# A change to a kernel

A Trainium2 kernel in raw Bass. Each change is traced through the code before it is run; then its result is given, and at the end why.

## The inputs

From the reference program:

~~~python
kernel_name = 'mk_audio_tower_d1_tok_audfeat512_r4_6028d5'
~~~

The reference program's inputs, by name, type and shape:

~~~text
x: float32 [8, 375, 128]
L0_tok_W: float32 [128, 640]
L0_tok_b: float32 [128]
L0_tok_gamma: float32 [128]
L0_tok_beta: float32 [128]
L0_attn_in_proj_w: float32 [512, 128]
L0_attn_x_proj_w: float32 [33, 256]
L0_attn_dt_w: float32 [256, 1]
L0_attn_dt_b: float32 [256]
L0_attn_conv_w: float32 [256, 1, 3]
L0_attn_conv_b: float32 [256]
L0_attn_A_log: float32 [256, 16]
L0_attn_D_param: float32 [256]
L0_attn_out_w: float32 [128, 256]
L0_attn_ln_g: float32 [256]
L0_attn_ln_b: float32 [256]
L0_ffn_w1: float32 [64, 128, 256]
L0_ffn_b1: float32 [64, 256]
L0_ffn_w2: float32 [64, 256, 128]
L0_ffn_b2: float32 [64, 128]
L0_ffn_router_w: float32 [128, 64]
L0_ffn_router_b: float32 [64]
~~~

## The kernel

This version passes the check below. Parts that the changes do not touch are left out, as marked.

~~~python
from contextlib import ExitStack
import numpy as np
import concourse.bass as bass
from concourse import mybir
F32 = mybir.dt.float32
F16 = mybir.dt.float16
BF16 = mybir.dt.bfloat16
ALU = mybir.AluOpType
ACT = mybir.ActivationFunctionType
AX = mybir.AxisListType
P = 128
SEQS, FRAMES, DIM = 8, 375, 128
TAPS = 5
T = FRAMES - TAPS + 1
TOKENS = SEQS * T
INNER, HALVES = 256, 2
STATES = 16
EXPERTS, HIDDEN, TOPK = 64, 256, 42
EPS = 1e-5
BIAS = 32
# ... lines 21 to 31 left out
BLOCKS = GROUP * HIDDEN // P
# ... lines 33 to 45 left out
def done(turn):
    return turn + 1 + BIAS
def build(nc, x, tok_w, tok_b, gamma, beta, in_w, xproj_w, dt_w, dt_b, conv_w, conv_b, a_log, d_par,
          out_w, ln_g, ln_b, w1, b1, w2, b2, router_w, router_b, out):
    with ExitStack() as kept:
        def keep(name, shape, dt=F32):
            return kept.enter_context(nc.sbuf_tensor(name, shape, dt))
        hT = keep("hT", [P, TOKENS])
        ident = keep("ident", [P, P])
        ones_ln = keep("ones_ln", [P, P])
# ... lines 56 to 71 left out
        with ExitStack() as for_tower:
            def keep_for_tower(name, shape):
                return for_tower.enter_context(nc.sbuf_tensor(name, shape, F32))
# ... lines 75 to 112 left out
    for at, num in enumerate(nums):
# ... lines 114 to 117 left out
def front(nc, kept, hT, ident, ones_ln, x, tok_w, tok_b, gamma, beta, later_loads):
    sems = []
    with ExitStack() as ctx:
        ctx.callback(clear, nc, sems)
        def sb(name, shape, dt=F32):
            return ctx.enter_context(nc.sbuf_tensor(name, shape, dt))
        def sem(name):
            sems.append(ctx.enter_context(nc.semaphore(name)))
            return sems[-1]
# ... lines 127 to 138 left out
        x_in = [sem(f"x_in{i}") for i in range(4)]
# ... lines 140 to 151 left out
        block = ctx.enter_context(nc.Block())
        @block.sync
        def _(sp):
            sp.dma_start(wrow[:], tok_w).then_inc(w_in, 16)
            for i, (a, z) in enumerate(load_tiles):
                sp.dma_start(rows[:, a:z, :], x_rows[a * P:z * P, :].rearrange("(n p) d -> p n d", p=P)
                             ).then_inc(x_in[i], 16)
            sp.dma_start(rows[0:LAST_ROWS, ROW_TILES - 1, :], x_rows[(ROW_TILES - 1) * P:ROWS, :]).then_inc(x_in[3], 16)
            for i, v in enumerate((tok_b, gamma, beta)):
                sp.dma_start(vecs[:, i:i + 1], v).then_inc(vecs_in, 16)
            for dst, src, into in later_loads:
                sp.dma_start(dst, src).then_inc(into, 16)
        @block.gpsimd
        def _(pool):
            pool.memset(ident[:], 0.0).then_inc(zeroed, 1)
            pool.wait_ge(zeroed, 1)
            pool.affine_select(out=ident[:], in_=ident[:], compare_op=ALU.not_equal, fill=1.0, base=0,
                               pattern=[[-1, P]], channel_multiplier=1).then_inc(ident_ready, 1)
            pool.memset(ones_ln[:], 1.0 / DIM).then_inc(ones_ready, 1)
        @block.tensor
        def _(pe):
# ... lines 173 to 201 left out
        def _(act):
# ... lines 203 to 213 left out
            for b in range(SEQS):
                act.wait_ge(conv_ready, b + 1)
                act.activation(hT[:, b * T:(b + 1) * T], conv[b % 4][:, 0:T], ACT.Identity,
                               bias=vecs[:, 0:1]).then_inc(y_ready, 1)
# ... lines 218 to 223 left out
            for b in range(SEQS):
                act.wait_ge(scaled, b + 1)
                act.activation(hT[:, b * T:(b + 1) * T], hT[:, b * T:(b + 1) * T], ACT.Relu,
                               bias=vecs[:, 2:3]).then_inc(normed, 1)
        @block.vector
        def _(dve):
            for b in range(SEQS):
                dve.wait_ge(y_ready, b + 1)
                dve.bn_stats(stats[:, b, :], hT[:, b * T:(b + 1) * T]).then_inc(stats_ready, 1)
            dve.wait_ge(stats_ready, SEQS)
            dve.bn_aggr(mv[:], stats[:].rearrange("p b s -> p (b s)")).then_inc(moments_ready, 1)
            dve.wait_ge(moments_ready, 1)
            dve.tensor_scalar(veps[:], mv[:, 1:2], EPS, None, ALU.add).then_inc(veps_ready, 1)
            dve.wait_ge(r0_squared, 1)
            dve.wait_ge(veps_ready, 1)
            dve.tensor_tensor(newton[:], r0sq[:], veps[:], ALU.mult).then_inc(newton_ready, 1)
            dve.wait_ge(newton_ready, 1)
            dve.tensor_scalar(newton[:], newton[:], -0.5, 1.5, ALU.mult, ALU.add).then_inc(newton_ready, 1)
            dve.wait_ge(newton_ready, 2)
            dve.tensor_tensor(rstd[:], newton[:], r0[:], ALU.mult).then_inc(rstd_ready, 1)
            dve.wait_ge(rstd_ready, 1)
            dve.wait_ge(vecs_in, 48)
            dve.tensor_tensor(gain[:], rstd[:], vecs[:, 1:2], ALU.mult).then_inc(gain_ready, 1)
            dve.wait_ge(gain_ready, 1)
            for b in range(SEQS):
                s = hT[:, b * T:(b + 1) * T]
                dve.tensor_scalar(s, s, mv[:, 0:1], gain[:, 0:1], ALU.subtract, ALU.mult).then_inc(scaled, 1)
def tower(nc, hT, ident, ones_ln, x_hi, x_lo, comb, weights, tower_in):
    sems = []
    with ExitStack() as ctx:
        ctx.callback(clear, nc, sems)
        def sb(name, shape, dt=F32):
            return ctx.enter_context(nc.sbuf_tensor(name, shape, dt))
        def bank(name, shape=(P, 512)):
            return ctx.enter_context(nc.psum_tensor(name, list(shape), F32))
        in_rows, xp_rows, out_rows, a_raw, taps, vec, dt_row, rw, rb = (
            weights[n] for n in ("in_rows", "xp_rows", "out_rows", "a_raw", "taps", "vec", "dt_row", "rw", "rb"))
        tap_rows = sb("tap_rows", [P, 3, HALVES, DIM])
        in_T = sb("in_T", [P, 3, HALVES, P])
        z_T = sb("z_T", [P, HALVES, P])
        xp_T = sb("xp_T", [P, HALVES, P])
# ... lines 265 to 267 left out
        a_capped = sb("a_capped", [P, HALVES, STATES])
        a_exp = sb("a_exp", [P, HALVES, STATES])
        a_neg = sb("a_neg", [P, HALVES, STATES])
        ones_row = sb("ones_row", [1, P])
        rw_half = sb("rw_half", [P, EXPERTS])
        ones_inner = sb("ones_inner", [P, P])
        pick_raw = sb("pick_raw", [P, 2 * STATES])
# ... lines 275 to 281 stand in the diff
        dt_quad = [sb(f"dt_quad{i}", [P, HALVES, T]) for i in range(2)]
        xc = [sb(f"xc{i}", [P, HALVES, T]) for i in range(2)]
        zg = [sb(f"zg{i}", [P, HALVES, T]) for i in range(2)]
        bc = [sb(f"bc{i}", [P, T], BF16) for i in range(2)]
        delta = [sb(f"delta{i}", [P, HALVES, T]) for i in range(2)]
# ... lines 287 to 293 stand in the diff
        yb, yz, cen2, sq2, yn = (sb(n, [P, HALVES, T]) for n in ("yb", "yz", "cen2", "sq2", "yn"))
        rs2, cen3, sq3, rs3, xn3 = (sb(n, [P, T]) for n in ("rs2", "cen3", "sq3", "rs3", "xn3"))
        eps, two = sb("eps", [P, 1]), sb("two", [P, 1])
        shift = [sb(f"shift{i}", [P, 1]) for i in range(2)]
        lnv, r0, r0sq, newton = (
            {i: sb(f"{n}{i}", [P, T]) for i in (1, 2, 3)} for n in ("lnv", "r0_", "r0sq", "newton"))
        top, ssum, srec, wsum, wrec = (sb(n, [P, 3]) for n in ("top", "ssum", "srec", "wsum", "wrec"))
        lg, ex, ew, wm = (sb(n, [P, 3, EXPERTS]) for n in ("lg", "ex", "ew", "wm"))
# ... lines 302 to 312 stand in the diff
        xp_zeroed, inner_ready, row_ready, pick_zeroed, pick_made, pick_ready = (
            sem(n) for n in ("xp_zeroed", "inner_ready", "row_ready", "pick_zeroed", "pick_made", "pick_ready"))
        tap_rows_ready, rw_ready = sem("tap_rows_ready"), sem("rw_ready")
        eps_ready, waited = sem("eps_ready"), sem("waited")
        zero_ready, a_capped_ready, a_exp_ready, a_neg_ready = (
            sem(n) for n in ("zero_ready", "a_capped_ready", "a_exp_ready", "a_neg_ready"))
        in_flipped, xp_flipped, out_flipped = sem("in_flipped"), sem("xp_flipped"), sem("out_flipped")
# ... lines 320 to 331 stand in the diff
            "cen1_ready", "rs1_ready", "xn1_ready", "rest_ready", "series_done", "delta_ready", "bx_ready", "scan_done",
            "y_ready2", "cen2_ready", "rs2_ready", "h_ready", "cen3_ready", "rs3_ready", "xn3_ready",
            "xlo_ready", "top_ready", "lg_ready", "ssum_ready", "srec_ready", "nsrec_ready", "qn_ready",
            "low_found", "low_dropped", "wm_ready", "wsum_ready", "wrec_ready", "bc_ready", "cw_ready", "comb_ready",
            *(f"vr_ready{i}" for i in (1, 2, 3)))}
# ... lines 337 to 343 stand in the diff
            return ap.unsqueeze(1).broadcast_to([P, HALVES, T])
        def over_experts(ap):
            return ap.unsqueeze(2).broadcast_to([P, 3, EXPERTS])
        NS = STATES
# ... lines 348 to 350 left out
        def rsqrt_scalar(act, i, b, var):
            act.wait_ge(ev[f"var{i}"], done(b))
            act.wait_ge(ev[f"rs{i}_ready"], done(b - 1))
            act.activation(lnv[i][:], var, ACT.Ln, bias=eps[:]).then_inc(ev[f"ln_taken{i}"], 1)
            act.wait_ge(ev[f"ln_taken{i}"], done(b))
            act.activation(r0[i][:], lnv[i][:], ACT.Exp, scale=-0.5).then_inc(ev[f"r0_ready{i}"], 1)
            act.wait_ge(ev[f"r0_ready{i}"], done(b))
            act.activation(r0sq[i][:], r0[i][:], ACT.Square).then_inc(ev[f"r0_squared{i}"], 1)
        def rsqrt_vector(dve, i, b, var, rs):
            dve.wait_ge(ev[f"r0_squared{i}"], done(b))
            dve.scalar_tensor_tensor(out=newton[i][:], in0=var, scalar=EPS, in1=r0sq[i][:],
                                     op0=ALU.add, op1=ALU.mult).then_inc(ev[f"vr_ready{i}"], 1)
            dve.wait_ge(ev[f"vr_ready{i}"], done(b))
            dve.scalar_tensor_tensor(out=rs[:], in0=newton[i][:], scalar=-3.0, in1=r0[i][:],
# ... lines 365 to 410 stand in the diff
            if at == WHEN["sq1"]:
# ... lines 412 to 448 stand in the diff
                act.activation(dt_rec[:], dt_exp[:], ACT.Ln, bias=two[:]).then_inc(ev["dtln_ready"], 1)
                act.wait_ge(ev["dtln_ready"], done(b))
                act.activation(dt_rec[:], dt_rec[:], ACT.Exp, scale=-1.0).then_inc(ev["dtrec_ready"], 1)
            if at == WHEN["dt_squares"]:
                act.wait_ge(ev["dts_ready"], done(b))
                act.activation(dt_s2[:], dt_s[:], ACT.Square).then_inc(ev["dts2_ready"], 1)
                act.wait_ge(ev["dts2_ready"], done(b))
                for i in range(2):
                    last = act.activation(dt_quad[i][:], dt_s2[:], ACT.Square, bias=shift[i][:])
                last.then_inc(ev["dtquad_ready"], 1)
        def pre_vector(dve, b, at):
            q = parity(b)
            b = turn(b)
# ... lines 462 to 474 stand in the diff
                                  ).then_inc(ev["bc_ready"], 1)
            for i, before in enumerate((dt_s, dt_quad[0])):
                if at == WHEN[f"series{i + 1}"]:
                    if i == 0:
                        dve.wait_ge(ev["dtquad_ready"], done(b))
                    else:
                        dve.wait_ge(ev["series_done"], done(2 * b))
                    dve.scalar_tensor_tensor(out=dt_quad[i][:], in0=dt_quad[i][:], scalar=FACTORS[i][1], in1=before[:],
                                             op0=ALU.add, op1=ALU.mult).then_inc(ev["series_done"], 1)
            if at == WHEN["delta"]:
                dve.wait_ge(ev["series_done"], done(2 * b + 1))
                dve.wait_ge(ev["dA_ready"], done(NS * (b - 1) - 1))
                dve.wait_ge(ev["dx_ready"], done(b - 2))
                dve.scalar_tensor_tensor(out=delta[q][:], in0=dt_quad[1][:], scalar=LEADING, in1=dt_pos[:],
                                         op0=ALU.mult, op1=ALU.add).then_inc(ev["delta_ready"], 1)
        def make_norm1(eng, b):
            b = turn(b)
            eng.wait_ge(ev["rs1_ready"], done(b))
            eng.wait_ge(ev["z_ready"], done(2 * b - 1))
            eng.tensor_tensor(xn1[:, 1:T + 1], cen1[:], rs1[:], ALU.mult).then_inc(ev["xn1_ready"], 1)
        def make_norm3(eng, b):
# ... lines 496 to 499 left out
            eng.tensor_tensor(xn3[:], cen3[:], rs3[:], ALU.mult).then_inc(ev["xn3_ready"], 1)
        def make_dt_s(eng, b):
            b = turn(b)
            eng.wait_ge(ev["dtrec_ready"], done(b))
            eng.tensor_tensor(dt_s[:], dt_exp[:], dt_rec[:], ALU.mult).then_inc(ev["dts_ready"], 1)
        def make_dx(eng, b):
            q = parity(b)
            b = turn(b)
            eng.wait_ge(ev["delta_ready"], done(b))
            eng.wait_ge(ev["bx_ready"], done(NS * (b - 1) - 1))
            eng.tensor_tensor(dx[q][:], delta[q][:], xc[q][:], ALU.mult).then_inc(ev["dx_ready"], 1)
        def make_gate(eng, b):
# ... lines 512 to 514 left out
            eng.tensor_tensor(yz[:], yb[:], zg[q][:], ALU.mult).then_inc(ev["gated"], 1)
        def make_norm2(eng, b):
            b = turn(b)
            eng.wait_ge(ev["rs2_ready"], done(b))
            eng.tensor_tensor(yn[:], cen2[:], over_halves(rs2[:]), ALU.mult).then_inc(ev["yn_ready"], 1)
# ... lines 520 to 540 left out
            if at == WHEN["rsqrt3_vector"]:
                make_norm3(dve, b)
        def cast_states(pe, b, s):
# ... lines 544 to 555 stand in the diff
                pe.wait_ge(ev["y_ready2"], done(turn(b) - 1))
            pe.wait_ge(ev["hc_ready"], done(n))
            for h in range(HALVES):
                last = pe.matmul(ysum[h][:, 0:T], ident[:], hc[s % DEEP][:, h, :], start=(s == 0), stop=(s == NS - 1))
            last.then_inc(ev["summed"], 1)
            if s == NS - 1:
                pe.wait_ge(ev["summed"], done(n))
                pe.sem_inc(ev["ysum_ready"], 1)
        def scan_tensor(pe, b, s, following, previous, beside):
# ... lines 565 to 571 left out
            elif previous:
                sum_states(pe, previous, s - LAG + NS)
            beside(1)
        def decays(act, b, s):
            q, n = parity(b), NS * turn(b) + s
            if s == 0:
                act.wait_ge(ev["delta_ready"], done(turn(b)))
            act.wait_ge(ev["scan_done"], done(n - DEEP))
# ... lines 580 to 595 stand in the diff
                decays(act, following, s + AHEAD - NS)
            beside(0)
            beside(1)
        def scan_vector(dve, b, s, following, previous, beside):
            q, n = parity(b), NS * turn(b) + s
# ... lines 601 to 621 stand in the diff
            beside(1)
        def post_tensor(pe, b, at):
            b = turn(b)
# ... lines 625 to 630 left out
            if at == WHEN["var2"]:
                pe.wait_ge(ev["sq2_ready"], done(b))
# ... lines 633 to 640 left out
            if at == WHEN["mean3"]:
                pe.wait_ge(ev["h_ready"], done(b))
                pe.matmul(post[:, 0:T], ones_ln[:], tokens(hT, b), start=True, stop=True).then_inc(ev["mean3"], 1)
            if at == WHEN["var3"]:
                pe.wait_ge(ev["sq3_ready"], done(b))
                pe.matmul(post[:, 0:T], ones_ln[:], sq3[:], start=True, stop=True).then_inc(ev["var3"], 1)
# ... lines 647 to 657 left out
        def post_scalar(act, b, at):
            b = turn(b)
            if at == WHEN["sq2"]:
                act.wait_ge(ev["cen2_ready"], done(b))
                act.activation(sq2[:], cen2[:], ACT.Square).then_inc(ev["sq2_ready"], 1)
            if at == WHEN["rsqrt2_scalar"]:
                rsqrt_scalar(act, 2, b, post[:, 0:T])
            if at == WHEN["sq3"]:
                act.wait_ge(ev["cen3_ready"], done(b))
                act.activation(sq3[:], cen3[:], ACT.Square).then_inc(ev["sq3_ready"], 1)
            if at == WHEN["rsqrt3_scalar"]:
                rsqrt_scalar(act, 3, b, post[:, 0:T])
            if at == WHEN["x_high"]:
                act.wait_ge(ev["xn3_ready"], done(b))
                act.activation(tokens(x_hi, b), xn3[:], ACT.Copy, scale=-0.5 * XSCALE).then_inc(ev["xhi_ready"], 1)
            if at == WHEN["exp"]:
                act.wait_ge(ev["lg_ready"], done(b))
                act.activation(ex[:], lg[:], ACT.Exp).then_inc(ev["ex_ready"], 1)
# ... lines 676 to 680 left out
            if at == WHEN["comb_high"]:
                act.wait_ge(ev["comb_flipped"], done(b))
                act.activation(tokens(comb, b), post[:, 0:T], ACT.Copy, scale=CSCALE).then_inc(ev["comb_hi_ready"], 1)
        def post_vector(dve, b, at):
# ... lines 685 to 743 left out
            if at == WHEN["weights"]:
                dve.wait_ge(ev["low_dropped"], done(ROUNDS * b + ROUNDS - 1))
                dve.scalar_tensor_tensor(out=wm[:], in0=qn[:, :, 0:EXPERTS], scalar=-2.0, in1=ew[:],
                                         op0=ALU.is_gt, op1=ALU.mult).then_inc(ev["wm_ready"], 1)
                dve.wait_ge(ev["wm_ready"], done(b))
                dve.tensor_reduce(wsum[:], wm[:], AX.X, ALU.add).then_inc(ev["wsum_ready"], 1)
# ... lines 750 to 756 left out
            if at == WHEN["comb_low"]:
                dve.wait_ge(ev["comb_hi_ready"], done(b))
                low = tokens(comb, b, parts=slice(EXPERTS, P))
                dve.scalar_tensor_tensor(out=low, in0=post[EXPERTS:P, 0:T], scalar=CSCALE, in1=low,
                                         op0=ALU.mult, op1=ALU.subtract).then_inc(ev["comb_ready"], 1)
# ... lines 762 to 768 left out
        def turn(b):
            return b[0]
        def parity(b):
            return b[1]
        def steps(eng, pre_stage, scan_stage, post_stage, b, with_pre=True, with_post=True):
            t, q = b
            following = (t + 1, 1 - q) if with_pre else None
# ... lines 776 to 783 left out
        def alone(eng, stage, b, first=0, last=2 * STATES - 1):
            for at in range(first, last + 1):
                stage(eng, b, at)
        def run(eng, pre_stage, scan_stage, post_stage, first=0):
# ... lines 788 to 790 left out
            if pre_alone:
                alone(eng, pre_alone, (0, 0), first=first)
            if scan_stage is scan_tensor:
# ... lines 794 to 800 stand in the diff
            with eng.Fori(0, SEQS // 2 - 1) as i:
                steps(eng, pre_stage, scan_stage, post_stage, (2 * i + 1, 1))
                steps(eng, pre_stage, scan_stage, post_stage, (2 * i + 2, 0))
            steps(eng, pre_stage, scan_stage, post_stage, (SEQS - 1, 1), with_pre=False)
            if scan_stage is scan_tensor:
                for s in range(NS - LAG, NS):
                    sum_states(eng, (SEQS - 1, 1), s)
            if post_alone:
                alone(eng, post_alone, (SEQS - 1, 1))
# ... lines 810 to 817 stand in the diff
            pool.memset(ones_inner[:], 1.0 / INNER).then_inc(inner_ready, 1)
            pool.memset(ones_row[:], 1.0).then_inc(row_ready, 1)
            pool.memset(pick_raw[:], 0.0).then_inc(pick_zeroed, 1)
            for i in range(3):
                pool.wait_ge(pick_zeroed if i == 0 else pick_made, max(i, 1))
                pool.affine_select(out=pick_raw[:], in_=pick_raw[:], compare_op=ALU.not_equal, fill=1.0,
                                   base=-32 * (i + 1), pattern=[[-1, 2 * STATES]], channel_multiplier=1
                                   ).then_inc(pick_made, 1)
            pool.wait_ge(pick_made, 3)
            pool.tensor_copy(pick[:], pick_raw[:]).then_inc(pick_ready, 1)
# ... lines 828 to 831 left out
            pool.memset(xn1[:, 0:1], 0.0).then_inc(zero_ready, 1)
            pool.memset(xn1[:, T + 1:T + 2], 0.0).then_inc(zero_ready, 1)
# ... lines 834 to 836 left out
        @block.tensor
        def _(pe):
            start(pe, pe_events)
            pe.wait_ge(tower_in, TOWER_IN)
            alone(pe, pre_tensor, (0, 0), last=WHEN["mean1"])
            pe.wait_ge(tap_rows_ready, 1)
            for i in range(3):
# ... lines 844 to 854 stand in the diff
            last.then_inc(out_flipped, 1)
            alone(pe, pre_tensor, (0, 0), first=WHEN["mean1"] + 1, last=WHEN["var1"])
            pe.wait_ge(out_copied, 1)
            for h in range(HALVES):
                last = pe.matmul(post[:, 2 * P:2 * P + 1], out_T[:, h, :], vec[:, 4, h:h + 1], start=(h == 0), stop=(h == 1))
# ... lines 860 to 868 left out
            run(pe, pre_tensor, scan_tensor, post_tensor, first=WHEN["var1"] + 1)
        @block.scalar
        def _(act):
            start(act, act_events)
            act.wait_ge(tower_in, TOWER_IN)
            act.wait_ge(a_capped_ready, 1)
            act.activation(a_exp[:], a_capped[:], ACT.Exp).then_inc(a_exp_ready, 1)
            alone(act, pre_scalar, (0, 0), last=WHEN["sq1"])
            act.wait_ge(in_flipped, 1)
# ... lines 878 to 884 stand in the diff
            act.wait_ge(eps_ready, 4)
            run(act, pre_scalar, scan_scalar, post_scalar, first=WHEN["sq1"] + 1)
        @block.vector
        def _(dve):
            start(dve, dve_events)
            dve.wait_ge(tower_in, TOWER_IN)
            for i in range(3):
                for h in range(HALVES):
                    last = dve.tensor_scalar(tap_rows[:, i, h, :], in_rows[:, h, :], taps[:, h, i:i + 1], None, ALU.mult)
# ... lines 894 to 897 left out
            dve.tensor_scalar(a_neg[:], a_exp[:], -1.0, None, ALU.mult).then_inc(a_neg_ready, 1)
            dve.tensor_scalar(rw_half[:], rw[:], -0.5, None, ALU.mult).then_inc(rw_ready, 1)
            dve.memset(xp_T[:], 0.0).then_inc(xp_zeroed, 1)
# ... lines 901 to 909 stand in the diff
            dve.wait_ge(out_copied, 1)
            for h in range(HALVES):
                last = dve.tensor_scalar(out_gT[:, h, :], out_T[:, h, :], vec[:, 3, h:h + 1], -0.5, ALU.mult, ALU.mult)
# ... lines 913 to 916 left out
            dve.wait_ge(zero_ready, 2 + DEEP)
            run(dve, pre_vector, scan_vector, post_vector, first=WHEN["center1"] + 1)
def experts(nc, hT, ident, x_hi, x_lo, comb, early, first_in, w1, w2, out):
    sems = []
    with ExitStack() as ctx:
        ctx.callback(clear, nc, sems)
        def sb(name, shape, dt=F32):
            return ctx.enter_context(nc.sbuf_tensor(name, shape, dt))
        def bank(name):
            return ctx.enter_context(nc.psum_tensor(name, [P, 512], F32))
# ... lines 927 to 943 left out
        def sem(name):
            sems.append(ctx.enter_context(nc.semaphore(name)))
            return sems[-1]
        stage_in = [sem(f"stage{i}_in") for i in range(2)]
        split_hi, split_lo = [sem(f"split{i}_hi") for i in range(2)], sem("split_lo")
        sel_zeroed, sel_made, sel_ready = sem("sel_zeroed"), sem("sel_made"), sem("sel_ready")
        b2_hi_ready, b2_ready = sem("b2_hi_ready"), sem("b2_ready")
        up_ready = [sem(f"up{h}_ready") for h in range(HALVES)]
        cast_ready, gelu_done, m_ready = sem("cast_ready"), sem("gelu_done"), sem("m_ready")
        hi_ready, down_done = sem("hi_ready"), sem("down_done")
        lo_ready = {"dve": sem("dve_lo_ready"), "pool": sem("pool_lo_ready")}
        o_ready, o_flipped, rows_ready, stored = (
            sem("o_ready"), sem("o_flipped"), sem("rows_ready"), sem("stored"))
# ... lines 957 to 963 left out
        def tokens(buf, b):
            return buf[:, bass.ds(b * T, T)]
# ... lines 966 to 1022 left out
        def gelu(act, b, grp, j):
            n = EXPERTS * b + GROUP * grp + j
            act.wait_ge(m_ready, done(n - 2))
            for h in range(HALVES):
                act.wait_ge(up_ready[h], done(n))
                act.activation(g[j % 2][:, h, :], up_bank[j % 2][h][:, 0:T], ACT.Gelu, scale=1 / (XSCALE * WSCALE),
                               bias=b1_T[:, bass.ds(BLOCKS * grp + HALVES * j + h, 1)]).then_inc(gelu_done, 1)
# ... lines 1030 to 1107 left out
        def sequence(eng, group, b, first=False, end=False, between=None):
            for u in range(2):
                group(eng, b, u, u, first, False, end, between)
            with eng.Fori(1, GROUPS // 2 - 1) as pair:
                for u in range(2):
                    group(eng, b, 2 * pair + u, u, first, False, end)
            for u in range(2):
                group(eng, b, GROUPS - 2 + u, u, first, u == 1, end)
        block = ctx.enter_context(nc.Block())
        @block.sync
        def _(sp):
            sp.sem_inc(stored, BIAS)
            def load(g, layer, i):
                sp.wait_ge(split_lo, SPLITS * g + 2 * layer + i - 1)
                sp.dma_start(*weight_load(stage, w1, w2, g, layer, i)).then_inc(stage_in[i], 16)
            for i in range(2):
                load(0, 1, i)
            with sp.Fori(1, GROUPS) as g:
                for layer in range(LAYERS):
                    for i in range(2):
                        load(g, layer, i)
            rows = out.rearrange("b t d -> (b t) d")
            with sp.Fori(0, SEQS) as b:
                sp.wait_ge(rows_ready, done(b))
                sp.dma_start(rows[bass.ds(b * T, 2 * P), :].rearrange("(n p) d -> p n d", p=P), o_rows[:, 0:2, :]
                             ).then_inc(stored, 16)
                sp.dma_start(rows[bass.ds(b * T + 2 * P, T - 2 * P), :], o_rows[0:T - 2 * P, 2, :]).then_inc(stored, 16)
            sp.wait_ge(stored, 16 * STORES * SEQS + BIAS)
        @block.gpsimd
        def _(pool):
            pool.sem_inc(lo_ready["pool"], BIAS)
            pool.memset(sel_raw[:], 0.0).then_inc(sel_zeroed, 1)
            for i in range(2):
                pool.wait_ge(sel_zeroed if i == 0 else sel_made, 1)
                pool.affine_select(out=sel_raw[:], in_=sel_raw[:], compare_op=ALU.not_equal, fill=SELSCALE,
                                   base=-(EXPERTS - 1) - EXPERTS * i, pattern=[[1, EXPERTS]], channel_multiplier=1
                                   ).then_inc(sel_made, 1)
            pool.wait_ge(sel_made, 2)
            UNITS = P // GROUP
            for a, z in ((0, GROUP), (GROUP, EXPERTS)):
                pool.tensor_copy(sel[:, a * UNITS:z * UNITS].rearrange("p (e r) -> p e r", r=UNITS),
                                 sel_raw[:, a:z].unsqueeze(2).broadcast_to([P, z - a, UNITS])).then_inc(sel_ready, 1)
            sequence(pool, gpsimd_group, 0, first=True)
            with pool.Fori(1, SEQS - 1) as b:
                sequence(pool, gpsimd_group, b)
            sequence(pool, gpsimd_group, SEQS - 1, end=True)
        @block.tensor
        def _(pe):
            for s in (*up_ready, cast_ready, down_done, o_flipped):
                pe.sem_inc(s, BIAS)
            pe.wait_ge(sel_ready, 1)
            pe.wait_ge(b2_ready, 1)
            spread(pe, 0, 0, 0)
            pe.wait_ge(split_lo, 2)
            for j in range(LAG):
                up(pe, 0, 0, j)
            sequence(pe, tensor_group, 0, first=True)
            with pe.Fori(1, SEQS - 1) as b:
                sequence(pe, tensor_group, b, between=lambda: turn_back(pe, b - 1))
            sequence(pe, tensor_group, SEQS - 1, end=True, between=lambda: turn_back(pe, SEQS - 2))
            turn_back(pe, SEQS - 1)
        @block.scalar
        def _(act):
            def copy_rows(b):
                act.wait_ge(o_flipped, done(b))
                act.wait_ge(stored, 16 * STORES * b + BIAS)
                act.copy(o_rows[:, 0:2, :], turned[:, 0:2 * P].rearrange("p (n d) -> p n d", d=P))
                act.copy(o_rows[0:T - 2 * P, 2, :], turned[0:T - 2 * P, 2 * P:3 * P]).then_inc(rows_ready, 1)
            for s in (gelu_done, hi_ready, rows_ready):
                act.sem_inc(s, BIAS)
            act.wait_ge(first_in, FIRST_IN)
            for i in range(2):
                split_high(act, 0, 0, i)
            act.copy(b2_hi[:], b2_in[:]).then_inc(b2_hi_ready, 1)
            act.preload_act_table_set("gelu_and_others")
            sequence(act, scalar_group, 0, first=True)
            with act.Fori(1, SEQS - 1) as b:
                sequence(act, scalar_group, b, between=lambda: copy_rows(b - 1))
            sequence(act, scalar_group, SEQS - 1, end=True, between=lambda: copy_rows(SEQS - 2))
            copy_rows(SEQS - 1)
        @block.vector
        def _(dve):
            def add_up(b):
                dve.wait_ge(down_done, done(EXPERTS * b + EXPERTS - 1))
                dve.wait_ge(o_flipped, done(b - 1))
                dve.scalar_tensor_tensor(out=o_T[:], in0=y[:, 0:T], scalar=1 / CSCALE, in1=tokens(hT, b),
                                         op0=ALU.mult, op1=ALU.add).then_inc(o_ready, 1)
            for s in (m_ready, lo_ready["dve"], o_ready):
                dve.sem_inc(s, BIAS)
            dve.wait_ge(first_in, FIRST_IN)
            for i in range(2):
                split_low(dve, 0, 0, i)
            dve.wait_ge(b2_hi_ready, 1)
            dve.tensor_tensor(b2_lo[:], b2_in[:], b2_hi[:], ALU.subtract).then_inc(b2_ready, 1)
            sequence(dve, vector_group, 0, first=True)
            with dve.Fori(1, SEQS - 1) as b:
                sequence(dve, vector_group, b, between=lambda: add_up(b - 1))
            sequence(dve, vector_group, SEQS - 1, end=True, between=lambda: add_up(SEQS - 2))
            add_up(SEQS - 1)
# ... lines 1207 to 1232 left out
~~~

## The check

Each version is built for the chip and then run in the instruction-level simulator with its race detector on. The run must end, and the outputs must be finite and agree with the reference within bounds. A version can fail by a data race, a semaphore race, a deadlock, NaN or inf, wrong values, a read of memory that it has not written, or a refusal by the build. The simulator fills memory that was never written with NaN and refuses most reads of bytes that still belong to an earlier tile.

## Change 1, to the kernel above

~~~diff
--- before.py
+++ after.py
@@ -275,7 +275,8 @@
         pick = sb("pick", [P, 2 * STATES], BF16)
         cen1, sq1, rs1 = (sb(n, [P, T]) for n in ("cen1", "sq1", "rs1"))
         xn1 = sb("xn1", [P, T + 2])
-        d_row = sb("d_row", [1, T])
+        dbc = sb("dbc", [64, T])
+        raw = sb("raw", [P, 2 * HALVES, T])
         rest = sb("rest", [P, T])
         dt_pos, dt_abs, dt_exp, dt_rec, dt_s, dt_s2 = (
             sb(n, [P, HALVES, T]) for n in ("dt_pos", "dt_abs", "dt_exp", "dt_rec", "dt_s", "dt_s2"))
@@ -287,7 +288,6 @@
         dx = [sb(f"dx{i}", [P, HALVES, T]) for i in range(2)]
         DEEP, CAST_AHEAD, AHEAD, LAG = 4, 2, 2, 2
         dA = [sb(f"dA{i}", [P, HALVES, T]) for i in range(DEEP)]
-        bx = [sb(f"bx{i}", [P, HALVES, T]) for i in range(2)]
         hs = [sb(f"hs{i}", [P, HALVES, T]) for i in range(DEEP)]
         cs = [sb(f"cs{i}", [P, T]) for i in range(DEEP)]
         hc = [sb(f"hc{i}", [P, HALVES, T]) for i in range(DEEP)]
@@ -302,11 +302,13 @@
         qn = sb("qn", [P, 3, QCOLS])
         low8 = sb("low8", [P, 3, 8])
         cw = sb("cw", [P, 3, 2, EXPERTS])
-        bank_b = [bank(f"bank_b{i}") for i in range(2)]
-        bank_c = bank("bank_c")
+        pair = [bank(f"pair{i}", (P, 2 * 512)) for i in range(2)]
         ysum = [bank(f"ysum{i}") for i in range(HALVES)]
-        pre = [bank(f"pre{i}") for i in range(2)]
+        pre = bank("pre")
         post = bank("post")
+        c_rows = [nc.dram_tensor(f"c_rows{i}", (STATES, T), F32).ap() for i in range(2)]
+        def scan_in(i):
+            return pair[i][:, 512 - T:512 + T]
         def sem(name):
             sems.append(ctx.enter_context(nc.semaphore(name)))
             return sems[-1]
@@ -320,12 +322,12 @@
         in_copied, xp_copied, out_copied = sem("in_copied"), sem("xp_copied"), sem("out_copied")
         bias_summed, bias_ready = sem("bias_summed"), sem("bias_ready")
         pe_events = {n: sem(n) for n in (
-            "mean1", "var1", "xin_ready", "z_ready", "dbc_ready", "dt_ready", "b_cast", "c_cast",
+            "mean1", "var1", "xin_ready", "z_ready", "dbc_ready", "dt_ready", "b_cast",
             "summed", "ysum_ready", "mean2", "var2", "proj_ready", "mean3", "var3", "logits_ready",
             "comb_flipped")}
         act_events = {n: sem(n) for n in (
-            "sq1_ready", "xc_ready", "zg_ready", "drow_ready", "dtabs_ready", "dtexp_ready", "dtln_ready",
-            "dtrec_ready", "dts2_ready", "dtquad_ready", "dA_ready", "c_copied", "sq2_ready", "sq3_ready", "xhi_ready", "ex_ready",
+            "sq1_ready", "raw_ready", "xc_ready", "zg_ready", "drow_ready", "dtabs_ready", "dtexp_ready", "dtln_ready",
+            "dtrec_ready", "dts2_ready", "dtquad_ready", "dA_ready", "sq2_ready", "sq3_ready", "xhi_ready", "ex_ready",
             "ew_ready", "comb_hi_ready", "bc_hi_ready", "bc_mid_ready",
             *(f"{n}{i}" for n in ("ln_taken", "r0_ready", "r0_squared") for i in (1, 2, 3)))}
         dve_events = {n: sem(n) for n in (
@@ -337,7 +339,8 @@
         pool_events = {n: sem(n) for n in (
             "dts_ready", "dx_ready", "hc_ready",
             "gated", "yn_ready")}
-        ev = {**pe_events, **act_events, **dve_events, **pool_events}
+        sp_events = {n: sem(n) for n in ("c_stored", *(f"c_in{i}" for i in range(DEEP)))}
+        ev = {**pe_events, **act_events, **dve_events, **pool_events, **sp_events}
         def tokens(buf, b, at=0, n=T, parts=slice(0, P)):
             return buf[parts, bass.ds(b * T + at, n)]
         def over_halves(ap):
@@ -365,46 +368,52 @@
                                      op0=ALU.add, op1=ALU.mult).then_inc(ev[f"rs{i}_ready"], 1)
         WHEN = {
             "mean1": 0, "center1": 2, "sq1": 5, "var1": 4, "rsqrt1_scalar": 7, "rsqrt1_vector": 9,
-            "norm1": 8, "x_in": 10, "silu": 12, "z_in": 11, "dbc": 15, "b_c_high": 16, "b_c_rest": 20,
-            "dt": 18, "b_c_mid": 21, "b_c_low": 29, "dt_abs": 20, "dt_exp": 20, "dt_rec": 20, "dt_s": 22,
-            "dt_squares": 22, "series1": 27, "series2": 28, "delta": 29, "dx": 27,
+            "norm1": 8, "x_in0": 9, "x_in1": 11, "z_in0": 13, "z_in1": 14, "raw0": 10, "raw1": 12, "raw2": 13, "raw3": 14,
+            "silu": 15, "dbc": 17, "b_c_high": 18, "b_c_rest": 20,
+            "dt0": 20, "dt1": 21, "b_c_mid": 22, "b_c_low": 29, "dt_abs0": 20, "dt_abs1": 21, "dt_exp": 22, "dt_rec": 22, "dt_s": 24,
+            "dt_squares": 24, "series1": 27, "series2": 28, "delta": 29, "dx": 27,
             "sum_up": 4, "gate": 3, "mean2": 6, "center2": 8, "sq2": 9, "var2": 9, "rsqrt2_scalar": 10,
             "rsqrt2_vector": 10, "norm2": 10, "out_proj": 11, "residual": 14, "mean3": 12, "center3": 15,
             "sq3": 13, "var3": 13, "rsqrt3_scalar": 14, "rsqrt3_vector": 19, "norm3": 17, "logits": 17,
-            "x_high": 23, "x_low": 30, "top": 21, "exp": 18, "probs": 22, "exp_again": 20, "drop1": 24,
+            "x_high": 23, "x_low": 30, "top": 21, "exp": 20, "probs": 22, "exp_again": 21, "drop1": 24,
             "drop2": 24, "drop3": 25, "weights": 26, "comb_flip": 23, "comb_high": 28, "comb_low": 31,
         }
         def pre_tensor(pe, b, at):
             q = parity(b)
             b = turn(b)
             if at == WHEN["mean1"]:
-                pe.wait_ge(ev["dtabs_ready"], done(b - 1))
-                pe.matmul(pre[0][:, 0:T], ones_ln[:], tokens(hT, b), start=True, stop=True).then_inc(ev["mean1"], 1)
+                pe.wait_ge(ev["dtabs_ready"], done(2 * b - 1))
+                pe.matmul(pre[:, 0:T], ones_ln[:], tokens(hT, b), start=True, stop=True).then_inc(ev["mean1"], 1)
             if at == WHEN["var1"]:
                 pe.wait_ge(ev["sq1_ready"], done(b))
-                pe.matmul(pre[1][:, 0:T], ones_ln[:], sq1[:], start=True, stop=True).then_inc(ev["var1"], 1)
-            if at == WHEN["x_in"]:
-                pe.wait_ge(ev["xn1_ready"], done(b))
+                pe.matmul(pre[:, 0:T], ones_ln[:], sq1[:], start=True, stop=True).then_inc(ev["var1"], 1)
+            for h in range(HALVES):
+                if at == WHEN[f"x_in{h}"]:
+                    if h == 0:
+                        pe.wait_ge(ev["xn1_ready"], done(b))
+                    else:
+                        pe.wait_ge(ev["raw_ready"], done(4 * b))
+                    for i in range(3):
+                        last = pe.matmul(pre[:, 0:T], in_T[:, i, h, :], xn1[:, i:i + T], start=(i == 0), stop=(i == 2))
+                    last.then_inc(ev["xin_ready"], 1)
+            for h in range(HALVES):
+                if at == WHEN[f"z_in{h}"]:
+                    pe.wait_ge(ev["raw_ready"], done(4 * b + 1 + h))
+                    pe.matmul(pre[:, 0:T], z_T[:, h, :], xn1[:, 1:T + 1], start=True, stop=True).then_inc(ev["z_ready"], 1)
+            if at == WHEN["dbc"]:
+                pe.wait_ge(ev["xc_ready"], done(b))
                 for h in range(HALVES):
-                    for i in range(3):
-                        last = pe.matmul(pre[h][:, 0:T], in_T[:, i, h, :], xn1[:, i:i + T], start=(i == 0), stop=(i == 2))
-                    last.then_inc(ev["xin_ready"], 1)
-            if at == WHEN["z_in"]:
-                for h in range(HALVES):
-                    pe.wait_ge(ev["xc_ready"], done(2 * b + h))
-                    pe.matmul(pre[h][:, 0:T], z_T[:, h, :], xn1[:, 1:T + 1], start=True, stop=True
-                              ).then_inc(ev["z_ready"], 1)
-            if at == WHEN["dbc"]:
-                pe.wait_ge(ev["zg_ready"], done(b))
-                for h in range(HALVES):
-                    last = pe.matmul(pre[0][:, 0:T], xp_T[:, h, :], xc[q][:, h, :], start=(h == 0), stop=(h == 1))
+                    last = pe.matmul(pre[:, 0:T], xp_T[:, h, :], xc[q][:, h, :], start=(h == 0), stop=(h == 1))
                 last.then_inc(ev["dbc_ready"], 1)
-            if at == WHEN["dt"]:
-                pe.wait_ge(ev["drow_ready"], done(b))
-                pe.wait_ge(ev["rest_ready"], done(b))
-                for h in range(HALVES):
-                    last = pe.matmul(pre[h][:, 0:T], dt_row[0:1, h * P:(h + 1) * P], d_row[0:1, :], start=True, stop=True)
-                last.then_inc(ev["dt_ready"], 1)
+            for h in range(HALVES):
+                if at == WHEN[f"dt{h}"]:
+                    if h == 0:
+                        pe.wait_ge(ev["drow_ready"], done(b))
+                        pe.wait_ge(ev["rest_ready"], done(b))
+                    else:
+                        pe.wait_ge(ev["dtabs_ready"], done(2 * b))
+                    pe.matmul(pre[:, 0:T], dt_row[0:1, h * P:(h + 1) * P], dbc[0:1, :], start=True, stop=True
+                              ).then_inc(ev["dt_ready"], 1)
         def pre_scalar(act, b, at):
             q = parity(b)
             b = turn(b)
@@ -412,37 +421,46 @@
                 act.wait_ge(ev["cen1_ready"], done(b))
                 act.activation(sq1[:], cen1[:], ACT.Square).then_inc(ev["sq1_ready"], 1)
             if at == WHEN["rsqrt1_scalar"]:
-                rsqrt_scalar(act, 1, b, pre[1][:, 0:T])
+                rsqrt_scalar(act, 1, b, pre[:, 0:T])
+            for i in range(2 * HALVES):
+                if at == WHEN[f"raw{i}"]:
+                    if i == 0:
+                        act.wait_ge(ev["zg_ready"], done(b - 1))
+                    if i < HALVES:
+                        act.wait_ge(ev["xin_ready"], done(2 * b + i))
+                        act.activation(raw[:, i, :], pre[:, 0:T], ACT.Identity, bias=vec[:, 0, i:i + 1]
+                                       ).then_inc(ev["raw_ready"], 1)
+                    else:
+                        act.wait_ge(ev["z_ready"], done(2 * b + i - HALVES))
+                        act.copy(raw[:, i, :], pre[:, 0:T]).then_inc(ev["raw_ready"], 1)
             if at == WHEN["silu"]:
                 act.preload_act_table_set("silu_and_others")
+                act.wait_ge(ev["raw_ready"], done(4 * b + 3))
                 act.wait_ge(ev["y_ready2"], done(b - 2))
-                for h in range(HALVES):
-                    act.wait_ge(ev["xin_ready"], done(2 * b + h))
-                    act.activation(xc[q][:, h, :], pre[h][:, 0:T], ACT.Silu, bias=vec[:, 0, h:h + 1]
-                                   ).then_inc(ev["xc_ready"], 1)
+                act.activation(xc[q][:], raw[:, 0:HALVES, :], ACT.Silu).then_inc(ev["xc_ready"], 1)
                 act.wait_ge(ev["gated"], done(b - 2))
-                for h in range(HALVES):
-                    act.wait_ge(ev["z_ready"], done(2 * b + h))
-                    last = act.activation(zg[q][:, h, :], pre[h][:, 0:T], ACT.Silu)
-                last.then_inc(ev["zg_ready"], 1)
+                act.activation(zg[q][:], raw[:, HALVES:2 * HALVES, :], ACT.Silu).then_inc(ev["zg_ready"], 1)
                 act.preload_act_table_set("natural_log_exp_and_others")
             if at == WHEN["b_c_high"]:
                 act.wait_ge(ev["dbc_ready"], done(b))
-                act.copy(d_row[0:1, :], pre[0][0:1, 0:T]).then_inc(ev["drow_ready"], 1)
-                act.wait_ge(ev["c_cast"], done(NS * (b - 1) - 1))
-                act.copy(bc[q][:], pre[0][:, 0:T]).then_inc(ev["bc_hi_ready"], 1)
+                act.wait_ge(ev["dt_ready"], done(2 * b - 1))
+                act.wait_ge(ev["c_stored"], 16 * b + BIAS)
+                act.copy(dbc[:], pre[0:64, 0:T]).then_inc(ev["drow_ready"], 1)
+                act.wait_ge(ev["b_cast"], done(NS * (b - 1) - 1))
+                act.copy(bc[q][:], pre[:, 0:T]).then_inc(ev["bc_hi_ready"], 1)
             if at == WHEN["b_c_mid"]:
                 act.wait_ge(ev["rest_ready"], done(b))
                 act.copy(bc[q][64:128, :], rest[64:128, :]).then_inc(ev["bc_mid_ready"], 1)
-            if at == WHEN["dt_abs"]:
-                act.wait_ge(ev["dt_ready"], done(b))
-                act.wait_ge(ev["delta_ready"], done(b - 1))
-                for h in range(HALVES):
-                    act.activation(dt_pos[:, h, :], pre[h][:, 0:T], ACT.Relu, bias=vec[:, 1, h:h + 1])
-                    last = act.activation(dt_abs[:, h, :], pre[h][:, 0:T], ACT.Abs, bias=vec[:, 1, h:h + 1])
-                last.then_inc(ev["dtabs_ready"], 1)
+            for h in range(HALVES):
+                if at == WHEN[f"dt_abs{h}"]:
+                    act.wait_ge(ev["dt_ready"], done(2 * b + h))
+                    if h == 0:
+                        act.wait_ge(ev["delta_ready"], done(b - 1))
+                    act.activation(dt_pos[:, h, :], pre[:, 0:T], ACT.Relu, bias=vec[:, 1, h:h + 1])
+                    act.activation(dt_abs[:, h, :], pre[:, 0:T], ACT.Abs, bias=vec[:, 1, h:h + 1]
+                                   ).then_inc(ev["dtabs_ready"], 1)
             if at == WHEN["dt_exp"]:
-                act.wait_ge(ev["dtabs_ready"], done(b))
+                act.wait_ge(ev["dtabs_ready"], done(2 * b + 1))
                 act.activation(dt_exp[:], dt_abs[:], ACT.Exp, scale=-1.0).then_inc(ev["dtexp_ready"], 1)
             if at == WHEN["dt_rec"]:
                 act.wait_ge(ev["dtexp_ready"], done(b))
@@ -462,13 +480,13 @@
             if at == WHEN["center1"]:
                 dve.wait_ge(ev["mean1"], done(b))
                 dve.wait_ge(ev["xn1_ready"], done(b - 1))
-                dve.tensor_tensor(cen1[:], tokens(hT, b), pre[0][:, 0:T], ALU.subtract).then_inc(ev["cen1_ready"], 1)
+                dve.tensor_tensor(cen1[:], tokens(hT, b), pre[:, 0:T], ALU.subtract).then_inc(ev["cen1_ready"], 1)
             if at == WHEN["rsqrt1_vector"]:
                 dve.wait_ge(ev["xn1_ready"], done(b - 1))
-                rsqrt_vector(dve, 1, b, pre[1][:, 0:T], rs1)
+                rsqrt_vector(dve, 1, b, pre[:, 0:T], rs1)
             if at == WHEN["b_c_rest"]:
                 dve.wait_ge(ev["bc_hi_ready"], done(b))
-                dve.tensor_tensor(rest[:], pre[0][:, 0:T], bc[q][:], ALU.subtract).then_inc(ev["rest_ready"], 1)
+                dve.tensor_tensor(rest[:], pre[:, 0:T], bc[q][:], ALU.subtract).then_inc(ev["rest_ready"], 1)
             if at == WHEN["b_c_low"]:
                 dve.wait_ge(ev["bc_mid_ready"], done(b))
                 dve.tensor_tensor(bc[q][96:128, :], rest[96:128, :], bc[q][96:128, :], ALU.subtract
@@ -544,12 +562,11 @@
             q, n = parity(b), NS * turn(b) + s
             if s == 0:
                 pe.wait_ge(ev["bc_ready"], done(turn(b)))
-            pe.wait_ge(ev["bx_ready"], done(n - 2))
-            pe.matmul(bank_b[s % 2][:, 0:T], pick[:, s:s + 1].broadcast_to([P, P]), bc[q][:], start=True, stop=True
-                      ).then_inc(ev["b_cast"], 1)
-            pe.wait_ge(ev["c_copied"], done(n - 1))
-            pe.matmul(bank_c[:, 0:T], pick[:, NS + s:NS + s + 1].broadcast_to([P, P]), bc[q][:], start=True, stop=True
-                      ).then_inc(ev["c_cast"], 1)
+            pe.wait_ge(ev["scan_done"], done(n - 2))
+            for h in range(HALVES):
+                last = pe.matmul(scan_in(s % 2)[:, h * T:(h + 1) * T], pick[:, s:s + 1].broadcast_to([P, P]), bc[q][:],
+                                 start=True, stop=True)
+            last.then_inc(ev["b_cast"], 1)
         def sum_states(pe, b, s):
             n = NS * turn(b) + s
             if s == 0:
@@ -580,16 +597,7 @@
             for h in range(HALVES):
                 last = act.activation(dA[s % DEEP][:, h, 1:T], delta[q][:, h, 1:T], ACT.Exp, scale=a_neg[:, h, s:s + 1])
             last.then_inc(ev["dA_ready"], 1)
-        def copy_c(act, b, s):
-            n = NS * turn(b) + s
-            act.wait_ge(ev["c_cast"], done(n))
-            act.wait_ge(ev["hc_ready"], done(n - DEEP))
-            act.copy(cs[s % DEEP][:], bank_c[:, 0:T]).then_inc(ev["c_copied"], 1)
         def scan_scalar(act, b, s, following, previous, beside):
-            if s + 1 < NS:
-                copy_c(act, b, s + 1)
-            elif following:
-                copy_c(act, following, 0)
             if s + AHEAD < NS:
                 decays(act, b, s + AHEAD)
             elif following:
@@ -601,21 +609,23 @@
             if s == 0:
                 dve.wait_ge(ev["dx_ready"], done(turn(b)))
             dve.wait_ge(ev["b_cast"], done(n))
-            dve.tensor_tensor(bx[s % 2][:], dx[q][:], over_halves(bank_b[s % 2][:, 0:T]), ALU.mult).then_inc(ev["bx_ready"], 1)
+            bx = scan_in(s % 2)
+            by_half = bx.rearrange("p (h t) -> p h t", t=T)
+            dve.tensor_tensor(by_half, dx[q][:], by_half, ALU.mult).then_inc(ev["bx_ready"], 1)
             beside(0)
             dve.wait_ge(ev["bx_ready"], done(n))
             dve.wait_ge(ev["dA_ready"], done(n))
             dve.wait_ge(ev["hc_ready"], done(n - DEEP))
             dve.tensor_tensor_scan(hs[s % DEEP][:].rearrange("p h t -> p (h t)"),
                                    dA[s % DEEP][:].rearrange("p h t -> p (h t)"),
-                                   bx[s % 2][:].rearrange("p h t -> p (h t)"), 0.0, ALU.mult, ALU.add
+                                   bx, 0.0, ALU.mult, ALU.add
                                    ).then_inc(ev["scan_done"], 1)
             beside(1)
         def scan_gpsimd(pool, b, s, following, previous, beside):
             n = NS * turn(b) + s
             beside(0)
             pool.wait_ge(ev["scan_done"], done(n))
-            pool.wait_ge(ev["c_copied"], done(n))
+            pool.wait_ge(ev[f"c_in{s % DEEP}"], 16 * (NS // DEEP * turn(b) + s // DEEP + 1) + BIAS)
             pool.wait_ge(ev["summed"], done(n - DEEP))
             pool.tensor_tensor(hc[s % DEEP][:], hs[s % DEEP][:], over_halves(cs[s % DEEP][:]), ALU.mult
                                ).then_inc(ev["hc_ready"], 1)
@@ -794,7 +804,6 @@
                 for s in range(CAST_AHEAD):
                     cast_states(eng, (0, 0), s)
             if scan_stage is scan_scalar:
-                copy_c(eng, (0, 0), 0)
                 for s in range(AHEAD):
                     decays(eng, (0, 0), s)
             steps(eng, pre_stage, scan_stage, post_stage, (0, 0), with_post=False)
@@ -810,8 +819,25 @@
         def start(eng, events):
             for name in events:
                 eng.sem_inc(ev[name], BIAS)
-        tap_banks = [ysum[0], ysum[1], bank_c]
+        tap_banks = [ysum[0], ysum[1], pair[0][:, 0:512]]
+        in_bank, xp_bank = pair[0][:, 512:1024], pair[1][:, 0:512]
         block = ctx.enter_context(nc.Block())
+        @block.sync
+        def _(sp):
+            start(sp, sp_events)
+            def load_states(t, q):
+                for s in range(NS):
+                    n = NS * t + s
+                    sp.wait_ge(ev["hc_ready"], done(n - DEEP))
+                    sp.dma_start(cs[s % DEEP][:], c_rows[q][s:s + 1, :].broadcast_to([P, T])).then_inc(ev[f"c_in{s % DEEP}"], 16)
+            def sequence(t, q):
+                sp.wait_ge(ev["drow_ready"], done(t))
+                sp.dma_start(c_rows[q], dbc[48:64, :]).then_inc(ev["c_stored"], 16)
+                sp.wait_ge(ev["c_stored"], 16 * (t + 1) + BIAS)
+                load_states(t, q)
+            with sp.Fori(0, SEQS // 2) as i:
+                for q in range(2):
+                    sequence(2 * i + q, q)
         @block.gpsimd
         def _(pool):
             start(pool, pool_events)
@@ -844,11 +870,11 @@
                 for h in range(HALVES):
                     pe.transpose(tap_banks[i][:, h * P:(h + 1) * P], tap_rows[:, i, h, :], ident[:])
             for h in range(HALVES):
-                last = pe.transpose(bank_b[0][:, h * P:(h + 1) * P], in_rows[:, HALVES + h, :], ident[:])
+                last = pe.transpose(in_bank[:, h * P:(h + 1) * P], in_rows[:, HALVES + h, :], ident[:])
             last.then_inc(in_flipped, 1)
             NX = 1 + 2 * STATES
             for h in range(HALVES):
-                last = pe.transpose(bank_b[1][:, h * P:h * P + NX], xp_rows[:, h * P:(h + 1) * P], ident[0:NX, 0:NX])
+                last = pe.transpose(xp_bank[:, h * P:h * P + NX], xp_rows[:, h * P:(h + 1) * P], ident[0:NX, 0:NX])
             last.then_inc(xp_flipped, 1)
             for h in range(HALVES):
                 last = pe.transpose(post[:, h * P:(h + 1) * P], out_rows[:, h * P:(h + 1) * P], ident[:])
@@ -878,7 +904,7 @@
             for i in range(3):
                 act.activation(in_T[:, i, :, :], tap_banks[i][:, 0:HALVES * P].rearrange("p (n e) -> p n e", e=P),
                                ACT.Copy, scale=-0.5)
-            act.activation(z_T[:], bank_b[0][:, 0:HALVES * P].rearrange("p (n e) -> p n e", e=P),
+            act.activation(z_T[:], in_bank[:, 0:HALVES * P].rearrange("p (n e) -> p n e", e=P),
                            ACT.Copy, scale=-0.5).then_inc(in_copied, 1)
             act.wait_ge(a_neg_ready, 1)
             act.wait_ge(zero_ready, 2 + DEEP)
@@ -901,9 +927,9 @@
             dve.wait_ge(xp_zeroed, 1)
             dve.wait_ge(xp_flipped, 1)
             for h in range(HALVES):
-                dve.tensor_copy(xp_T[:, h, 0:1], bank_b[1][:, h * P:h * P + 1])
+                dve.tensor_copy(xp_T[:, h, 0:1], xp_bank[:, h * P:h * P + 1])
                 for g in range(1, 4):
-                    last = dve.tensor_copy(xp_T[:, h, 32 * g:32 * (g + 1)], bank_b[1][:, h * P + 1:h * P + 1 + 2 * STATES])
+                    last = dve.tensor_copy(xp_T[:, h, 32 * g:32 * (g + 1)], xp_bank[:, h * P + 1:h * P + 1 + 2 * STATES])
             last.then_inc(xp_copied, 1)
             dve.wait_ge(out_flipped, 1)
             dve.tensor_copy(out_T[:], post[:, 0:HALVES * P].rearrange("p (h d) -> p h d", d=P)).then_inc(out_copied, 1)
~~~

### Trace

1. The diff in order.
   - SBUF: `d_row` and both `bx` go; `dbc` [64,T] and `raw` [P,4,T] come.
   - PSUM: `bank_b`, `bank_c` and two `pre` banks become `pair[0..1]` of 1024 columns and one `pre`; `scan_in` is a slice of `pair`.
   - DRAM: `c_rows[0..1]`, [16,T].
   - Semaphores: `c_cast` and `c_copied` go; `raw_ready`, `c_stored` and `c_in0..3` come; `xc_ready` now counts 1 per turn, `dt_ready` and `dtabs_ready` 2.
   - `WHEN` is retimed; `pre_tensor` and `pre_scalar` are serialised through one bank.
   - `cast_states` drops C and waits for `scan_done`; `copy_c` is removed; the scan reads PSUM; GpSimd waits on `c_in`.
   - A tower sync block stores and broadcasts the C rows. Set-up transposes use slices of `pair`.

2. Space. T = 375-5+1 = 371. PSUM takes 4 + 2 + 1 + 1 = 8 banks, the chip's count. SBUF: +1484 for `dbc`, -1484 for `d_row`, +5936 for `raw`, -2*2968 = -5936 for `bx`. Net 0.

3. Does a matmul cross a bank? `pair[i][:, 512 - T:512 + T]` is columns 141 to 883. Half 0 writes 141:512 and half 1 writes 512:883, so each stays in one bank, and each has `start=True` in its own bank. Closed by the `512 - T` start.

4. Operands of the scan. `dve.tensor_tensor(by_half, dx[q][:], by_half, ALU.mult)` has one SBUF and one PSUM input and an fp32 PSUM output. `tensor_tensor_scan` has `dA` in SBUF and `bx` in PSUM. The Trainium skill's PSUM page allows one PSUM tensor input per VectorE instruction. The advanced-details page says one instruction may read several PSUM banks. GpSimd touches only `hs`, `cs` and `hc`, all SBUF. The write over two banks stays as residual doubt.

5. `pair` reuse. Cast n waits `scan_done >= done(n - 2)`. n=0: 31, met by the bias 32. n=2: 33, scan 0 finished. n=16 (next turn, s=0): 47, scan 14 finished. NS is even, so slot parity continues. The scan waits `bx_ready done(n)`, so the in-place product is finished too. Casts and the DVE use different pairs at any time. Closed.

6. Does the stronger wait close a cycle? PE at step s casts s+2 and needs scan s, while DVE runs `beside(0)` (at=2s) before scan s. The position of the cast inside `scan_tensor` is left out; taking it first is the worst case. A DVE task at even 2s must then not need a PE task at 2s or later. center1 2 needs mean1 0; sum_up 4 needs the sums of steps 0 and 1; center2 8 needs mean2 6; rsqrt2_vector 10 needs ACT 10, hence var2 9; residual 14 needs out_proj 11; b_c_rest 20 needs dbc 17 through ACT 18; probs 22 needs ACT exp 20, hence logits 17. All lie in earlier PE steps. Among the tasks where PE waits for a later DVE slot: mean3 12 waits residual 14, and DVE needs `b_cast` 7 and out_proj 11, both from PE step 5; logits 17 feeds from DVE 19 at the latest, needing cast 9 from PE step 7; comb_flip 23 against weights 26 needs cast 13 from PE step 11. No cycle.

7. Same-slot pairs. At 13 PE has z_in0 and var3, ACT has raw2 and sq3. A cycle would need PE and ACT to order pre and post oppositely; both go through the one `steps` function, whose body is left out. Either common order works: raw2 needs z_in0, var3 needs sq3, sq3 needs DVE 15, which needs `dA` 7 from ACT step 5. At 20 and 21: dt0 needs `rest_ready` (DVE 20), dt_abs0 needs dt0, dt1 needs dt_abs0, dt_abs1 needs dt1. exp 20 needs the logits minus their maximum at DVE 21, whose scan 10 needs only `dA` 10 from ACT step 8. Runs through.

8. The one `pre` bank, turn b.
   - mean1 waits `dtabs_ready done(2b - 1)`: 32 at b=0, 34 at b=1, 46 at b=7, both halves each time.
   - var1 waits sq1, which follows cen1, so the DVE read is over.
   - x_in0 waits xn1, after rs1, after both readers of the variance.
   - x_in1 waits `done(4b)` (raw0), z_in0 `done(4b+1)`, z_in1 `done(4b+2)`.
   - dbc waits `xc_ready`, which follows `raw_ready done(4b + 3)`.
   - dt0 waits `drow_ready` and `rest_ready`; rest follows `bc_hi_ready`, so every dbc reader is done. dt1 waits `dtabs_ready done(2b)`.
   - DVE and ACT never read the bank together: DVE's variance read follows `r0_squared1`, its rest read follows `bc_hi_ready`. No collision.

9. `raw`, `xc`, `zg`. raw0 waits `zg_ready done(b - 1)`, after both Silu reads. `xc[q]` keeps the `y_ready2` wait and `zg[q]` keeps `gated`. Each Silu reads complete raw halves. Bias moved into the Identity copy gives the same argument. `xc_ready` waits inside left-out lines cannot be checked. The Ln/Exp set is loaded again after Silu; exp 20 and dt_exp 22 come after it, and rsqrt3 at 14 precedes the Silu load at 15.

10. The contents of `dbc`. `xp_T` columns 32:64 hold B then C, so output partitions 48:64 are C and row 0 is dt. `act.copy(dbc[:], pre[0:64, 0:T])` writes all 64 rows, and zeroed columns give finite rows between. Rewriting waits for `dt_ready done(2b - 1)` and `c_stored >= 16b + 32`: b=0 needs 32, b=1 needs 48, b=7 needs 144. `bc[q]` now waits `b_cast done(NS*(b-1)-1)`, every cast of turn b-2. Closed.

11. Sync queue. Is the DRAM read ordered after the store? `sp.wait_ge(ev["c_stored"], 16 * (t + 1) + BIAS)` stands between them, as the DMA page requires. Load n waits hc n-4, so `cs[s % 4]` is free. Only one load per `c_in` semaphore is in flight, because hc n-4 itself waited for the previous load. Values: t=0, s=0 gives 48; t=3, s=9 gives 16*(12+2+1)+32 = 272; t=7, s=15 gives 16*32+32 = 544. Each equals the total after that load and no other increment can meet it.

12. Could the store of turn t+2 overwrite `c_rows[q]` while turn t is being read? Before it, SP waited for hc of 16(t+1)+11 while loading turn t+1. GpSimd reached that only after every `c_in` wait of turn t. Ordered. The step-0 broadcast is on the source, which may repeat.

13. SP and ACT cycle? ACT at 18 of turn b-1 needs store b-1. SP issues it after the loads of b-2, which need hc up to 16(b-2)+11, all earlier. Turn 0: the store needs only `drow_ready` from the lone pre stage. The last loads are awaited by GpSimd and the last store by SP, before the clears.

14. Set-up. Taps use `ysum` and pair[0] bank 0, z uses pair[0] bank 1, x_proj uses pair[1] bank 0. The ACT and DVE copies end in `in_copied` and `xp_copied`; PE's waits on them are in left-out lines, but the first x_in and dbc matmuls need the same data before any cast. No new hazard shows.

15. Weighing. No fault is established. The riskiest new access is the broadcast of C from DRAM into `cs`, closed by the `c_stored` wait and by `hc_ready done(n - DEEP)`. Next is the later release of the casts, which step 6 runs without a cycle. Doubt remains over the two-bank PSUM write and the left-out lines. The forecast is a pass.

Verdict before the run: it passes the check (chance of passing: 80 in 100).

### Result

The version passed the check.

## Why change 1 passed

A near version failed with a semaphore race:

~~~text
SemaphoreRace: Pool (I-508) waits for semaphore $232 c_in >= 48, which can be met by SP (I-312) (incremented it to 32), SP (I-336) (incremented it to 48) and also by SP (I-312) (incremented it to 32), SP (I-348) (incremented it to 96): on hardware the wait may pass after either.
~~~

From that version to this one:

~~~diff
--- before.py
+++ after.py
@@ -340,5 +340,5 @@
             "dts_ready", "dx_ready", "hc_ready",
             "gated", "yn_ready")}
-        sp_events = {n: sem(n) for n in ("c_stored", "c_in")}
+        sp_events = {n: sem(n) for n in ("c_stored", *(f"c_in{i}" for i in range(DEEP)))}
         ev = {**pe_events, **act_events, **dve_events, **pool_events, **sp_events}
         def tokens(buf, b, at=0, n=T, parts=slice(0, P)):
@@ -376,5 +376,5 @@
             "rsqrt2_vector": 10, "norm2": 10, "out_proj": 11, "residual": 14, "mean3": 12, "center3": 15,
             "sq3": 13, "var3": 13, "rsqrt3_scalar": 14, "rsqrt3_vector": 19, "norm3": 17, "logits": 17,
-            "x_high": 23, "x_low": 30, "top": 21, "exp": 18, "probs": 22, "exp_again": 20, "drop1": 24,
+            "x_high": 23, "x_low": 30, "top": 21, "exp": 20, "probs": 22, "exp_again": 21, "drop1": 24,
             "drop2": 24, "drop3": 25, "weights": 26, "comb_flip": 23, "comb_high": 28, "comb_low": 31,
         }
@@ -626,5 +626,5 @@
             beside(0)
             pool.wait_ge(ev["scan_done"], done(n))
-            pool.wait_ge(ev["c_in"], 16 * (n + 1) + BIAS)
+            pool.wait_ge(ev[f"c_in{s % DEEP}"], 16 * (NS // DEEP * turn(b) + s // DEEP + 1) + BIAS)
             pool.wait_ge(ev["summed"], done(n - DEEP))
             pool.tensor_tensor(hc[s % DEEP][:], hs[s % DEEP][:], over_halves(cs[s % DEEP][:]), ALU.mult
@@ -830,5 +830,5 @@
                     n = NS * t + s
                     sp.wait_ge(ev["hc_ready"], done(n - DEEP))
-                    sp.dma_start(cs[s % DEEP][:], c_rows[q][s:s + 1, :].broadcast_to([P, T])).then_inc(ev["c_in"], 16)
+                    sp.dma_start(cs[s % DEEP][:], c_rows[q][s:s + 1, :].broadcast_to([P, T])).then_inc(ev[f"c_in{s % DEEP}"], 16)
             def sequence(t, q):
                 sp.wait_ge(ev["drow_ready"], done(t))
~~~

The easiest place to break was the hand-over of the C rows. The sync queue may issue the loads for n = 0 to 3 without waiting for any product, because `sp.wait_ge(ev["hc_ready"], done(n - DEEP))` asks for at most done(-1) = 32, the bias.

With one shared `c_in`, GpSimd waited for `16 * (n + 1) + BIAS`, which is 48 at n = 0. The message says that wait could be met by I-336 (to 48) or by I-348 (to 96). From 32, the value 96 is the fourth load's total, so these are likely the loads for n = 0 and n = 3.

The rule is in the message (different increments can meet one wait) and in the DMA page. A DMA's 16 increments come from engines that finish independently, so buffers that are in flight together and waited for one at a time need separate semaphores.

The passing version has `c_in0` to `c_in3`, one per `cs` slot. The next load on a slot waits for `hc_ready` of n-4, and that product came after GpSimd's wait for the slot's previous load. So one load per semaphore is in flight, and the totals 48 (turn 0, s = 0) and 544 (turn 7, s = 15) are exact.

The DRAM read is kept behind the store by `sp.wait_ge(ev["c_stored"], 16 * (t + 1) + BIAS)`.

The trace in hindsight. The forecast was right, and step 11 decided it: it found one load in flight per `c_in` semaphore, and its 48, 272 and 544 recount correctly.

Step 7 is false in "scan 10 needs only `dA` 10 from ACT step 8". The code also waits for `b_cast` done(10) = 43 and `hc_ready` done(6) = 39. No cycle follows: cast 10 is issued at PE step 8, and the run finished.

Steps 6, 7, 9 and 14 rested partly on left-out lines: the body of `steps`, the place of the cast in `scan_tensor`, and the set-up waits. The pass settles those for the simulator. It also settles there the doubt of step 4, a VectorE write over two PSUM banks; on the chip that is not run.

To carry over. When a PSUM copy is replaced by DMA loads into rotating buffers, count how many loads can be in flight before the first consumer wait. If there is more than one and each is waited for alone, give each slot its own semaphore, with the reload held until the slot's previous load has been waited for and used.
